# A change to a kernel

A Trainium2 kernel in raw Bass. Each change is traced through the code before it is run; then its result is given, and at the end why.

## The inputs

From the reference program:

~~~python
kernel_name = 'mk_vit_tower_cls_d1_tok_img768_r4_fcd72c'
~~~

The reference program's inputs, by name, type and shape:

~~~text
x: float32 [4, 3, 512, 192]
cls_tok: float32 [1, 1, 192]
L0_tok_freq_bands: float32 [6]
L0_tok_W: float32 [192, 6912]
L0_attn_w_qkv: float32 [192, 768]
L0_attn_temp: float32 [12, 1]
L0_attn_w_out: float32 [768, 192]
L0_attn_b_out: float32 [192]
L0_ffn_gate_w: float32 [8, 192]
L0_ffn_shared_gate: float32 [2, 768, 192]
L0_ffn_shared_up: float32 [2, 768, 192]
L0_ffn_shared_down: float32 [2, 192, 768]
L0_ffn_routed_gate: float32 [8, 768, 192]
L0_ffn_routed_up: float32 [8, 768, 192]
L0_ffn_routed_down: float32 [8, 192, 768]
~~~

## The kernel

This version passes the check below. Parts that the changes do not touch are left out, as marked.

~~~python
from contextlib import ExitStack, contextmanager
import numpy as np
import concourse.bass as bass
from concourse import mybir
F32 = mybir.dt.float32
F16 = mybir.dt.float16
I32 = mybir.dt.int32
U32 = mybir.dt.uint32
ALU = mybir.AluOpType
ACT = mybir.ActivationFunctionType
AX_X = mybir.AxisListType.X
B, SEQ, D = 4, 512, 192
P = 128
NX = B * SEQ
NT = NX // P + 1
CLS = NT - 1
T = NX + B
TPB = SEQ // P
KH = D // 2
BANDS = 6
VALS = 3 * D
XB = VALS // P
LEFT = VALS - XB * P
STEPS = XB * BANDS + BANDS // 2
HALF = NX // 2
HT_ = HALF // P
NH, DH = 12, 64
INNER = NH * DH
CH = INNER // P
HPC = P // DH
NE, NS = 8, 2
FF = 768
FC = FF // P
SLOT_TILES = (2 * T - NE) // P + NE
# ... lines 35 to 43 stand in the diff
COLS = 6
class Chain:
    def __init__(self, eng, sem):
        self.eng, self.sem, self.count, self.loops = eng, sem, 0, 0
    def __call__(self, ins):
        ins.then_inc(self.sem, 1)
# ... lines 50 to 52 left out
    def loop(self, trips, links):
        before = self.loops
        with self.eng.Fori(0, trips) as i:
            self.loops = before + i * links
            first = self.count
            yield i
            assert self.count == first + links, (self.count - first, links)
        self.loops = before
        self.count += links * (trips - 1)
def vit_tower(nc, x_t, freqs, w_tok, cls4, w_qkv, temp, w_out, b_out, gate_t, gu, sh_dn, ex_dn,
# ... lines 63 to 65 left out
    limit = nc.sbuf_base + nc.sbuf_bytes_remaining
    used = {}
    def at(name, shape, offset, dt=F32):
        size = -(-int(np.prod(shape[1:])) * (2 if dt == F16 else 4) // 32) * 32
        used[name] = nc.alloc_sbuf_tensor_at(name, shape, dt, offset=offset)
        assert offset + size <= limit, (name, offset + size, limit)
        return used[name], offset + size
    with ctx:
        o = base
        h_res, o = at("h_res", [P, NT, D], o)
        x16, _ = at("x16", [KH, 2, 2, T], o, F16)
        xn_t, o = at("xn_t", [KH, 2, T], o)
        ident, o = at("ident", [P, P], o)
        ones, o = at("ones", [P, P], o)
        tri, o = at("tri", [P, P], o)
# ... lines 81 to 84 left out
        gate_sb, o = at("gate_sb", [KH, 2, NE], o)
        iota_sb, o = at("iota_sb", [P, SLOT_TILES + NE], o)
        valid_sb, o = at("valid_sb", [P, NT], o)
        before, _ = at("before", [1, SLOT_TILES, NE], o)
        place, _ = at("place", [P, NT, NE], o)
        logit, o = at("logit", [P, NT, NE], o)
        mask, _ = at("mask", [P, NT, NE], o)
        score, o = at("score", [P, NT, NE], o)
        top, o = at("top", [P, NT, 8], o)
        total, _ = at("total", [P, NT, NE], o)
# ... lines 95 to 101 left out
        weight, o = at("weight", [P, 2, NT], o)
# ... lines 103 to 110 left out
        peak, o = at("peak", [P, 2], o)
        root, o = at("root", [P, 1], o)
# ... lines 113 to 143 stand in the diff
        scratch, o = at("scratch", [P, SEQ], o)
        w_out_b, o = at("w_out_b", [P, CH, D], o)
# ... lines 146 to 150 left out
        soft, o = at("soft", [NH, 4], o)
        dots, o = at("dots", [P, CH], o)
# ... lines 153 to 160 stand in the diff
        xn, _ = at("xn", [P, NT, D], xn_at)
        zeros, _ = at("zeros", [P, 4, D], xn_at)
        sh_dn_sb, sh16, sh_raw = [], [], []
        for i in range(NS):
            t_, o = at(f"sh_dn{i}", [P, FC, D], rest_at)
            sh_dn_sb.append(t_)
            sh_raw.append(at(f"sh_raw{i}", [KH, 2, 2 * FF], o + PIECE * 4)[0])
# ... lines 168 to 177 stand in the diff
        sx_t[0], o = at("sx_t0", [KH, 2, 2, P], o, F16)
# ... lines 179 to 191 stand in the diff
        def sem(name):
            return ctx.enter_context(nc.semaphore(name))
        s_const = sem("constants_loaded")
        s_x = [sem(f"x_{name}_loaded") for name in ("first_block", "half0", "half1")]
        s_wtok = [sem(f"w_tok_{name}_loaded") for name in ("first", "rest")]
# ... lines 197 to 204 left out
        s_used = sem("features_used")
# ... lines 206 to 212 left out
        s_xnt = sem("normalised_columns_ready")
        s_hb = sem("bias_added")
        s_q = sem("projection_ready")
        s_qe = sem("projection_evacuated")
        s_nl = sem("norm_weights_ready")
        s_lg = sem("logits_ready")
        s_mx = sem("logit_maximum_ready")
# ... lines 220 to 224 left out
        s_y = sem("attention_out_ready")
        s_ye = sem("attention_out_added")
        s_stage = [sem(f"weights_staged{i}") for i in range(2)]
        s_norm = sem("weight_norms_taken")
        s_peak = sem("weight_peak_ready")
        s_peakt = sem("weight_peak_moved")
# ... lines 231 to 237 stand in the diff
        s_mask = sem("mask_ready")
        s_cnt = sem("counts_ready")
# ... lines 240 to 242 left out
        s_shw = [sem(f"shared{i}_weights_loaded") for i in range(2)]
        s_exw = sem("expert_gate_up_loaded")
        s_exd = sem("expert_down_loaded")
        s_gu = sem("shared_gate_up_ready")
        s_silu = sem("shared_silu_ready")
        s_h = sem("shared_hidden_ready")
        s_dn = sem("shared_hidden_used")
        s_ya = sem("shared_out_added")
# ... lines 251 to 262 left out
        s_gat = [sem(f"rows_gathered{b}") for b in range(B + 1)]
        s_out = sem("out_stored")
        block = ctx.enter_context(nc.Block())
        def tile_rows(t):
            return P if t < CLS else B
        def columns(t):
            return slice(t * P, t * P + tile_rows(t))
        def tiles_of(group, last):
            own = [group * TPB + t for t in range(TPB)]
            return own + [CLS] if group == (B - 1 if last else 0) else own
# ... lines 273 to 279 stand in the diff
            return nc.vector.tensor_scalar(high, raw, w_up[0:KH], None, ALU.mult)
        def low_part(low, high, raw):
            return nc.vector.scalar_tensor_tensor(out=low, in0=raw, scalar=w_up[0:KH], in1=high, op0=ALU.mult, op1=ALU.subtract)
        @block.sync
        def _(sp):
# ... lines 285 to 309 left out
            for n in range(SLOT_TILES // 4):
                sp.dma_start(zero_rows[n], zeros[:]).then_inc(s_zeroed, 16)
            gu_flat = gu.rearrange("e k a n -> (e k a n)").rearrange("(p n) -> p n", p=P)
            for n in range(2):
                sp.dma_start(stage[:, n], gu_flat[:, n * NORM:(n + 1) * NORM]).then_inc(s_stage[n], 16)
            with sp.Fori(1, NORM_PIECES // 2) as i:
# ... lines 316 to 328 stand in the diff
            sp.wait_ge(s_ya, B + 2)
            sp.dma_start(sh_raw[1][:], gu[1]).then_inc(s_shw[1], 16)
            sp.dma_start(sh_dn_sb[1][:], sh_dn[1]).then_inc(s_shw[1], 16)
            with sp.Fori(0, SLOT_TILES // 2 - 1) as i:
                for n in range(2):
                    sp.wait_ge(s_xt, 2 * i + n + 1)
# ... lines 335 to 342 left out
        def _(pool):
            nc.gpsimd.memset(zeros[:], 0.0).then_inc(s_zero, 1)
            pool.wait_ge(s_attnw, 16 * 6)
            for g in range(B):
                pool.wait_ge(s_xn, g + 1)
# ... lines 348 to 353 stand in the diff
                    pool.wait_ge(s_xnt, NT + at_ + 1)
                    nc.gpsimd.tensor_tensor(x16[:, 1, :, columns(t)], cols_sb[:, at_ % COLS, :, 0:r], x16[:, 0, :, columns(t)],
                                            ALU.subtract).then_inc(s_xl, 1)
            pool.wait_ge(s_slot, 2)
            pool.wait_ge(s_zeroed, 16 * (SLOT_TILES // 4))
            for t in range(NT):
                r = tile_rows(t)
                for j in range(2):
# ... lines 362 to 377 stand in the diff
            for t in range(NT):
                r = tile_rows(t)
                for j in range(2):
                    nc.gpsimd.indirect_dma_start(
                        gat[0:r, j, t, :], None, slots_y,
                        bass.IndirectOffsetOnAxis(ap=slot[0:r, j, t:t + 1], axis=0)).then_inc(s_gat[t // TPB], 16)
        @block.scalar
        def _(act):
# ... lines 386 to 400 left out
            def deviations(n, group):
                act.wait_ge(s_var, n * B + group + 1)
                first, own = group * TPB, tiles_of(group, n == 1)
                ins = nc.scalar.activation(std[:, first:first + TPB], mean_var[:, first:first + TPB, 1], ACT.Sqrt, bias=eps_sb[:])
                if CLS in own:
                    ins = nc.scalar.activation(std[0:B, CLS:CLS + 1], mean_var[0:B, CLS, 1:2], ACT.Sqrt, bias=eps_sb[0:B])
                ins.then_inc(s_std, 1)
            def norm_columns(n, group):
                for j, t in enumerate(tiles_of(group, n == 1)):
                    r = tile_rows(t)
                    act.wait_ge(s_xnp, n * NT + order(n, group) + j + 1)
                    moved = ps[0:KH, bank(n, group, j), 0:2 * r].rearrange("p (k n) -> p k n", k=2)
                    if n == 0:
                        nc.scalar.copy(xn_t[:, :, columns(t)], moved).then_inc(s_xnt, 1)
                        continue
                    at_ = order(n, group) + j
                    if at_ >= COLS:
                        act.wait_ge(s_xl, at_ - COLS + 1)
                        act.wait_ge(s_rl, at_ - COLS + 1)
                    nc.scalar.mul(cols_sb[:, at_ % COLS, :, 0:r], moved, X_UP)
                    nc.scalar.mul(x16[:, 0, :, columns(t)], moved, X_UP).then_inc(s_xnt, 1)
# ... lines 422 to 455 left out
            norm_columns(0, 2)
            norm_columns(0, 3)
# ... lines 458 to 480 stand in the diff
                                     scale=gu_down[:]).then_inc(s_rs, 1)
            def hidden_columns(j, n):
                act.wait_ge(s_ht, j + 1)
                nc.scalar.copy(hid_t[n][:], ps[:, 6:8, :].rearrange("p a n -> p (a n)")[:, 0:FF].rearrange("p (c n) -> p c n", c=FC)).then_inc(s_hte, 1)
# ... lines 485 to 491 left out
            with act.Fori(1, SLOT_TILES // 2) as i:
                for n in range(2):
                    hidden_columns(2 * i + n - 1, 1 - n)
                    silu(2 * i + n, n)
                    store(2 * i + n - 1, 1 - n)
# ... lines 497 to 503 stand in the diff
            nc.vector.memset(half_pi[:], float(np.pi / 2))
            nc.vector.memset(eps_sb[:], EPS)
            nc.vector.memset(ones[:], 1.0).then_inc(s_used, RING)
            nc.vector.memset(std[:], 1.0).then_inc(s_feat, 2 * RING)
            nc.vector.memset(rstd[:], 1.0).then_inc(s_ye, 1)
# ... lines 509 to 534 left out
            def normalise(n, group):
                own = tiles_of(group, n == 1)
                dve.wait_ge(s_std, n * B + group + 1)
                first = group * TPB
                if CLS in own:
                    nc.vector.reciprocal(rstd[0:B, CLS:CLS + 1], std[0:B, CLS:CLS + 1])
                link(nc.vector.reciprocal(rstd[:, first:first + TPB], std[:, first:first + TPB]))
                for t in own:
                    r = tile_rows(t)
                    last = nc.vector.tensor_scalar(xn[0:r, t], h_res[0:r, t, :], mean_var[0:r, t, 0:1], rstd[0:r, t:t + 1],
                                                   ALU.subtract, ALU.mult)
                last.then_inc(s_xn, 1)
# ... lines 547 to 583 left out
            def norms(b):
                dve.wait_ge(s_qe, b * (CH + 1) + CH + 1)
                link(nc.vector.tensor_tensor(norm_sq[:], norm_sq[:], w_sq[:, bass.ds(b % 2, 1), :, SEQ].rearrange("p a c -> p (a c)"), ALU.add))
                link(nc.vector.tensor_scalar(norm_sq[:], norm_sq[:], 1e-24, None, ALU.max))
# ... lines 588 to 595 stand in the diff
                nc.vector.tensor_reduce(soft[:, 0:1], lg[:], AX_X, ALU.max, negate=True).then_inc(s_mx, 1)
                dve.wait_ge(s_exp, b + 1)
# ... lines 598 to 619 left out
            def attended(b):
                dve.wait_ge(s_y, b + 1)
                for t in range(TPB):
                    last = nc.vector.tensor_tensor(h_res[:, bass.ds(b * TPB + t, 1), :], y_tile(t).rearrange("p (a d) -> p a d", a=1),
                                                   h_res[:, bass.ds(b * TPB + t, 1), :], ALU.add)
                last.then_inc(s_ye, 1)
                dve.wait_ge(s_ye, b + 2)
                for t in range(TPB):
                    last = nc.vector.bn_stats(stats[:, bass.ds(b * TPB + t, 1)].rearrange("p a s -> p (a s)"),
                                              h_res[:, bass.ds(b * TPB + t, 1), :].rearrange("p a d -> p (a d)"))
                link(last)
            dve.wait_ge(s_hb, NT)
            norms(0)
            with link.loop(B - 1, 19 + 1) as b:
# ... lines 634 to 660 stand in the diff
            nc.vector.tensor_tensor(logit[:], lg_ps, over_experts(row[:, 0]), ALU.subtract).then_inc(s_rm, 1)
# ... lines 662 to 674 left out
            def picks():
# ... lines 676 to 683 left out
                for j in range(2):
                    last = nc.vector.tensor_tensor(weight[:, j], top[:, :, j], row[:, 0], ALU.mult)
                link(last)
# ... lines 687 to 693 stand in the diff
                link(last)
                link(nc.vector.tensor_tensor(place[:], total[:], place[:], ALU.subtract))
                link(nc.vector.tensor_tensor(place[:], place[:], in_tile, ALU.add))
                link(nc.vector.tensor_scalar(tiles_i[:], total[:, CLS], 1.0 / P, 0.5 - 0.5 / P, ALU.mult, ALU.add))
                link(nc.vector.tensor_copy(tiles_f[:, 0], tiles_i[:]))
                link(nc.vector.tensor_tensor_scan(tiles_f[:, 1], ones[:, 0:NE], tiles_f[:, 0], 0.0, ALU.mult, ALU.add))
                link(nc.vector.tensor_tensor(tiles_f[:, 2], tiles_f[:, 1], tiles_f[:, 0], ALU.subtract))
                link(nc.vector.tensor_scalar(tiles_f[:, 2], tiles_f[:, 2], float(P), None, ALU.mult))
            def slots():
# ... lines 703 to 708 left out
                link(nc.vector.tensor_tensor(before[:], tiles_f[0:1, 1:2].to_broadcast([1, SLOT_TILES, NE]),
# ... lines 710 to 761 stand in the diff
                moved = ps[0:KH, 3 * n, 0:2 * P].rearrange("p (k n) -> p k n", k=2)
                nc.vector.tensor_scalar(sx_t[n][:, 0], moved, X_UP, None, ALU.mult).then_inc(s_xte, 1)
                dve.wait_ge(s_xte, 2 * j + 1)
                nc.vector.scalar_tensor_tensor(out=sx_t[n][:, 1], in0=moved, scalar=X_UP, in1=sx_t[n][:, 0],
                                               op0=ALU.mult, op1=ALU.subtract).then_inc(s_xte, 1)
# ... lines 767 to 788 left out
            for n in range(2):
# ... lines 790 to 809 stand in the diff
            def tokens(step, r, w, first, last):
                for which in range(2):
                    pe.wait_ge(s_feat, 2 * RING + 2 * step + which + 1)
                    for j in range(HT_):
                        ins = mm(ps[:, j, 0:D], feat[r][:, which, j * P:(j + 1) * P], w(which),
# ... lines 815 to 817 left out
            for half in range(2):
# ... lines 819 to 826 left out
                with pe.Fori(1, XB) as c:
                    for k in range(BANDS):
                        tokens(half * STEPS + c * BANDS + k, k % RING,
                               lambda a: flat[:, bass.ds((c * BANDS + k) * 2 * D + a * D, D)], False, False)
# ... lines 831 to 842 stand in the diff
            def project(b, chunks):
                for c in chunks:
                    if c >= 2:
                        pe.wait_ge(s_qe, b * (CH + 1) + c - 1)
                    for k in range(2):
                        ins = mm(ps[:, c % 2, :], w_qkv_sb[:, k, c * P:(c + 1) * P], xn_t[:, k, bass.ds(b * SEQ, SEQ)],
# ... lines 849 to 856 left out
            def logits(b):
                pe.wait_ge(s_nl, b + 1)
                half_ = bass.ds(b % 2, 1)
                for c in range(CH):
                    mm(ps[0:NH, 3, :], norm_lhs[:, c], w_sq[:, half_, c, 0:SEQ], start=c == 0, stop=c == CH - 1)
# ... lines 862 to 870 stand in the diff
                    mm(ps[:, 6 + c % 2, :], spread_sb[:, c], pi[:, 0:SEQ], start=True, stop=True).then_inc(s_pb, 1)
            def attention_out(b):
                pe.wait_ge(s_wo, 2 * b + 2)
                pe.wait_ge(s_ye, b + 1)
                for c in range(CH):
                    for t in range(TPB):
                        ins = mm(y_tile(t), wp[:, c, t * P:(t + 1) * P], w_out_b[:, c], start=c == 0 and t % 2 == 0, stop=c == CH - 1,
                                 skip_group_check=True)
                ins.then_inc(s_y, 1)
# ... lines 880 to 895 left out
            with pe.Fori(0, B - 1) as b:
                logits(b)
                pe.wait_ge(s_qe, (b + 1) * (CH + 1))
                project(b + 1, range(CH // 2))
                spread_pi(b)
                project(b + 1, range(CH // 2, CH))
# ... lines 902 to 975 stand in the diff
            def slot_transposes(n, loads):
                pe.wait_ge(s_sxe[n], 16 * loads)
                for k in range(2):
                    ins = nc.tensor.transpose(ps[0:KH, 3 * n, k * P:(k + 1) * P], sx[:, n, k * KH:(k + 1) * KH], ident[:])
                ins.then_inc(s_xt, 1)
            def gate_up(n, e, parts):
# ... lines 982 to 989 stand in the diff
                pe.wait_ge(s_rh, j + 1)
                pe.wait_ge(s_rye, j + 1)
                for c in range(FC):
                    ins = nc.tensor.transpose(ps[:, 6 + c // 4, (c % 4) * P:(c % 4 + 1) * P], hid[:, n, c * P:(c + 1) * P], ident[:])
                ins.then_inc(s_ht, 1)
# ... lines 995 to 1016 left out
            last = SLOT_TILES - 1
            e = [expert_of(last - 1), expert_of(last)]
            routed(last, 1, e[1], e[0], None)
            hidden_transposes(last, 1)
# ... lines 1021 to 1030 stand in the diff
    full = w[:XB * P].reshape(XB, P, BANDS, 2, D).transpose(1, 0, 2, 3, 4).reshape(P, XB * BANDS, 2, D)
    left = w[XB * P:].reshape(LEFT, BANDS // 2, 2, 2, D).transpose(2, 0, 1, 3, 4).reshape(P, BANDS // 2, 2, D)
# ... lines 1033 to 1072 left out
~~~

## The check

Each version is built for the chip and then run in the instruction-level simulator with its race detector on. The run must end, and the outputs must be finite and agree with the reference within bounds. A version can fail by a data race, a semaphore race, a deadlock, NaN or inf, wrong values, a read of memory that it has not written, or a refusal by the build. The simulator fills memory that was never written with NaN and refuses most reads of bytes that still belong to an earlier tile.

## Change 1, to the kernel above

~~~diff
--- before.py
+++ after.py
@@ -35,9 +35,11 @@
 SLOTS = SLOT_TILES * P
 EPS = 1e-5
 RING = 3
+GU = 2 * 2 * FF
 PIECE = 512
-GU_PIECES = 2 * 2 * FF // PIECE
-GU = 2 * 2 * FF
+GU_PIECES = GU // PIECE
+ROW = 2 * FF
+PER_BLOCK = (2 * NE - 1) // (B - 1)
 X_UP = 4096.0
 NORM_PIECES = 2 * (XB - 1) * BANDS
 NORM = (NS + NE) * KH * GU // P // NORM_PIECES
@@ -113,31 +115,20 @@
         w_up, o = at("w_up", [P, 1], o)
         gu_down, o = at("gu_down", [P, 1], o)
         experts_at = o
-        down_at = experts_at + (NE * GU + PIECE) * 4
+        pad_at = experts_at + NE * GU * 4
+        down_at = pad_at + ROW * 4
         rest_at = down_at + NE * FC * D * 4
         o = experts_at
         x_sb, o = at("x_sb", [P, XB + 1, NX], o)
-        w_tok_sb, o = at("w_tok_sb", [P, STEPS, 2, D], o)
         feat = []
         for r in range(RING):
             t_, o = at(f"feat{r}", [P, 2, HALF], o)
             feat.append(t_)
         turns, o = at("turns", [P, HALF], o, I32)
         phase = []
-        for r in range(RING):
-            t_, o = at(f"phase{r}", [P, 2, HALF], o)
-            phase.append(t_)
-        freq_sb, o = at("freq_sb", [P, BANDS + BANDS // 2], o)
-        w_qkv_sb, o = at("w_qkv_sb", [KH, 2, INNER], o)
-        w_out_sb, o = at("w_out_sb", [P, CH, D], o)
-        heads_sb, o = at("heads_sb", [P, CH, NH], o)
-        spread_sb, o = at("spread_sb", [NH, CH, P], o)
-        temp_sb, o = at("temp_sb", [NH, 1], o)
-        bias_sb, o = at("bias_sb", [P, D], o)
-        stage, o = at("stage", [P, 2, NORM], o)
-        weight_norms, o = at("weight_norms", [P, NORM_PIECES], o)
-        assert o <= limit - NT * D * 4
-        o = experts_at
+        t_, phases_end = at("phase0", [P, 2, HALF], o)
+        phase.append(t_)
+        cols_sb, o = at("cols", [KH, COLS, 2, P], experts_at)
         w_sb, o = at("w_sb", [P, 2, CH, SEQ + 1], o)
         w_sq, o = at("w_sq", [P, 2, CH, SEQ + 1], o)
         wp, o = at("wp", [P, CH, SEQ + 1], o)
@@ -153,8 +144,24 @@
         cls_dots, o = at("cls_dots", [P, CH], o)
         neg_attn, o = at("neg_attn", [P, CH], o)
         wp_cls, o = at("wp_cls", [P, CH, B], o)
-        ex16 = nc.alloc_sbuf_tensor_at("ex16", [KH, NE * GU_PIECES * 2 * PIECE], F16, offset=experts_at)
-        ex_raw = nc.alloc_sbuf_tensor_at("ex_raw", [KH, NE, 2, 2 * FF], F32, offset=experts_at + PIECE * 4)
+        o = max(o, phases_end)
+        w_qkv_sb, o = at("w_qkv_sb", [KH, 2, INNER], o)
+        w_out_sb, o = at("w_out_sb", [P, CH, D], o)
+        heads_sb, o = at("heads_sb", [P, CH, NH], o)
+        spread_sb, o = at("spread_sb", [NH, CH, P], o)
+        temp_sb, o = at("temp_sb", [NH, 1], o)
+        bias_sb, o = at("bias_sb", [P, D], o)
+        assert o <= down_at
+        for r in range(1, RING):
+            t_, o = at(f"phase{r}", [P, 2, HALF], o)
+            phase.append(t_)
+        w_tok_sb, o = at("w_tok_sb", [P, STEPS, 2, D], o)
+        freq_sb, o = at("freq_sb", [P, BANDS + BANDS // 2], o)
+        stage, o = at("stage", [P, 2, NORM], o)
+        weight_norms, o = at("weight_norms", [P, NORM_PIECES], o)
+        assert o <= limit - NT * D * 4
+        ex16 = nc.alloc_sbuf_tensor_at("ex16", [KH, NE * GU * 2], F16, offset=experts_at)
+        ex_raw = nc.alloc_sbuf_tensor_at("ex_raw", [KH, NE, 2, 2 * FF], F32, offset=experts_at + ROW * 4)
         ex_dn_sb, o = at("ex_dn_sb", [P, NE, FC, D], down_at)
         assert o == rest_at
         xn_at = (limit - NT * D * 4) // 32 * 32
@@ -168,10 +175,8 @@
             t_, o = at(f"sh16_{i}", [KH, GU_PIECES, 2, PIECE], o, F16)
             sh16.append(t_)
         shared_end = o
-        cols_sb, _ = at("cols", [KH, COLS, 2, P], shared_end + PIECE * 4)
-        sh_silu, o = at("sh_silu", [P, 2, SEQ], o)
         sh_h, o = at("sh_h", [P, 2, SEQ], o)
-        assert o <= xn_at
+        assert max(o, shared_end + PIECE * 4) <= xn_at
         o = xn_at
         sx, o = at("sx", [P, 2, D], o)
         sx_t = [None, None]
@@ -179,13 +184,12 @@
         sx_t[1], o = at("sx_t1", [KH, 2, 2, P], o, F16)
         hid, o = at("hid", [P, 2, FF], o)
         sy, o = at("sy", [P, 2, D], o)
-        o = shared_end + PIECE * 4
+        o = pad_at
         hid_t = [None, None]
         hid_t[0], o = at("hid_t0", [P, FC, P], o)
         hid_t[1], o = at("hid_t1", [P, FC, P], o)
-        assert o <= xn_at
+        assert o <= down_at
         o = experts_at
-        sh_silu1, o = at("sh_silu1", [P, 2, SEQ], o)
         sh_h1, o = at("sh_h1", [P, 2, SEQ], o)
         gat, o = at("gat", [P, 2, NT, D], o)
         ps = ctx.enter_context(nc.psum_tensor("ps", [P, 8, 512], F32))
@@ -231,7 +235,8 @@
         s_root = sem("weight_root_ready")
         s_xl = sem("low_columns_ready")
         s_split = [sem(f"shared{i}_weights_split") for i in range(NS)]
-        s_exsplit = sem("expert_weights_split")
+        s_exhigh = sem("expert_high_parts_ready")
+        s_exlow = sem("expert_low_parts_ready")
         s_rl = sem("router_logits_ready")
         s_rm = sem("router_maximum_taken")
         s_re = sem("router_exp_ready")
@@ -273,7 +278,11 @@
         def order(n, group):
             return group * TPB + (group > 0 and n == 0)
         def bank(n, group, j):
-            return 4 + (order(n, group) + j) % 4
+            return 4 + (order(0, group) + j) % 4 if n == 0 else (order(1, group) + j) % 2
+        TRANSPOSED = (4, 2)
+        CLASS_UNIT = B * FC
+        def unit(s, b, c):
+            return s * (CLASS_UNIT + 1) + b * FC + c
         def y_tile(t, r=P):
             return ps[0:r, 4 + t // 2, (t % 2) * D:(t % 2 + 1) * D]
         def high_part(high, raw):
@@ -316,13 +325,14 @@
                 for n in range(2):
                     sp.wait_ge(s_norm, 2 * i + n - 1)
                     sp.dma_start(stage[:, n], gu_flat[:, bass.ds((2 * i + n) * NORM, NORM)]).then_inc(s_stage[n], 16)
-            sp.wait_ge(s_ye, B + 2)
+            sp.wait_ge(s_used, 2 * STEPS + RING)
             sp.dma_start(sh_raw[0][:], gu[0]).then_inc(s_shw[0], 16)
             sp.dma_start(sh_dn_sb[0][:], sh_dn[0]).then_inc(s_shw[0], 16)
             for e in range(NE):
+                sp.dma_start(ex_dn_sb[:, e], ex_dn[e]).then_inc(s_exd, 16)
+            sp.wait_ge(s_ye, B + 2)
+            for e in range(NE):
                 sp.dma_start(ex_raw[:, e], gu[NS + e]).then_inc(s_exw, 16)
-            for e in range(NE):
-                sp.dma_start(ex_dn_sb[:, e], ex_dn[e]).then_inc(s_exd, 16)
             sp.wait_ge(s_scat, 16 * 2 * NT)
             for n in range(2):
                 sp.dma_start(sx[:, n], slots_x[n * P:(n + 1) * P, :]).then_inc(s_sxe[n], 16)
@@ -348,6 +358,19 @@
                 for t in tiles_of(g, False):
                     r = tile_rows(t)
                     nc.gpsimd.tensor_tensor(h_res[0:r, t], h_res[0:r, t], bias_sb[0:r, :], ALU.add).then_inc(s_hb, 1)
+            def split_shared(i):
+                pool.wait_ge(s_shw[i], 32)
+                flat_raw = sh_raw[i][:].rearrange("p k n -> p (k n)")
+                for p in range(GU_PIECES):
+                    raw, (high, low) = flat_raw[:, p * PIECE:(p + 1) * PIECE], (sh16[i][:, p, 0], sh16[i][:, p, 1])
+                    nc.gpsimd.tensor_scalar(raw, raw, w_up[0:KH], None, ALU.mult).then_inc(s_split[i], 1)
+                    pool.wait_ge(s_split[i], 3 * p + 1)
+                    nc.gpsimd.tensor_copy(high, raw).then_inc(s_split[i], 1)
+                    pool.wait_ge(s_split[i], 3 * p + 2)
+                    nc.gpsimd.tensor_tensor(low, raw, high, ALU.subtract).then_inc(s_split[i], 1)
+                    pool.wait_ge(s_split[i], 3 * p + 3)
+            pool.wait_ge(s_nl, 1)
+            split_shared(0)
             for g in range(B):
                 for j, t in enumerate(tiles_of(g, True)):
                     at_, r = order(1, g) + j, tile_rows(t)
@@ -362,16 +385,7 @@
                     nc.gpsimd.indirect_dma_start(
                         slots_x, bass.IndirectOffsetOnAxis(ap=slot[0:r, j, t:t + 1], axis=0),
                         xn[0:r, t, :], None).then_inc(s_scat, 16)
-            pool.wait_ge(s_shw[1], 32)
-            flat_raw = sh_raw[1][:].rearrange("p k n -> p (k n)")
-            for p in range(GU_PIECES):
-                raw, (high, low) = flat_raw[:, p * PIECE:(p + 1) * PIECE], (sh16[1][:, p, 0], sh16[1][:, p, 1])
-                nc.gpsimd.tensor_scalar(raw, raw, w_up[0:KH], None, ALU.mult).then_inc(s_split[1], 1)
-                pool.wait_ge(s_split[1], 3 * p + 1)
-                nc.gpsimd.tensor_copy(high, raw).then_inc(s_split[1], 1)
-                pool.wait_ge(s_split[1], 3 * p + 2)
-                nc.gpsimd.tensor_tensor(low, raw, high, ALU.subtract).then_inc(s_split[1], 1)
-                pool.wait_ge(s_split[1], 3 * p + 3)
+            split_shared(1)
             for n in range(2):
                 pool.wait_ge(s_rst[n], 16 * (SLOT_TILES // 2))
             pool.wait_ge(s_ry, SLOT_TILES)
@@ -458,23 +472,38 @@
             with act.Fori(0, B - 1) as b:
                 exponentials(b)
                 attention_columns(b + 1)
+            for g in range(B - 1):
+                deviations(1, g)
             exponentials(B - 1)
-            for g in range(B):
-                deviations(1, g)
-                if g >= 1:
-                    norm_columns(1, g - 1)
+            for g in range(B - 1):
+                norm_columns(1, g)
+            deviations(1, B - 1)
             norm_columns(1, B - 1)
             act.wait_ge(s_rm, 1)
             nc.scalar.activation(score[:], logit[:], ACT.Exp, scale=1.0 / X_UP).then_inc(s_re, 1)
-            def shared(s, silu):
-                def block_(first, n):
-                    for c in range(FC):
-                        act.wait_ge(s_gu, first + c + 1)
-                        nc.scalar.activation(silu[:, c % 2, 0:n], ps[:, 2 * (c % 2), 0:n], ACT.Silu, scale=gu_down[:]).then_inc(s_silu, 1)
-                with act.Fori(0, B) as b:
-                    block_((s * (B + 1) + b) * FC, SEQ)
-                block_((s * (B + 1) + B) * FC, B)
-            shared(0, sh_silu)
+            def silu_chunk(u, c, hidden):
+                act.wait_ge(s_gu, u + 1)
+                act.wait_ge(s_dn, u + 1)
+                nc.scalar.activation(hidden[:, c % 2], ps[:, 2 * (c % 2), :], ACT.Silu, scale=gu_down[:]).then_inc(s_silu, 1)
+            def silu_class(u, hidden):
+                act.wait_ge(s_gu, u + 1)
+                act.wait_ge(s_dn, u + 1)
+                nc.scalar.activation(hidden[:, 0, 0:FC * B], ps[:, 0, 0:FC * B], ACT.Silu, scale=gu_down[:]).then_inc(s_silu, 1)
+            raw_flat = ex_raw[:].rearrange("p e k n -> p (e k n)")
+            def high_part(p):
+                act.wait_ge(s_exlow, p)
+                nc.scalar.activation(ex16[:, bass.ds(p * (2 * ROW), ROW)], raw_flat[:, bass.ds(p * ROW, ROW)], ACT.Copy,
+                                     scale=w_up[0:KH]).then_inc(s_exhigh, 1)
+            for c in range(FC):
+                silu_chunk(unit(0, 0, c), c, sh_h)
+            act.wait_ge(s_exw, 16 * NE)
+            with act.Fori(1, B) as b:
+                for c in range(FC):
+                    silu_chunk(unit(0, b, c), c, sh_h)
+                    if c < PER_BLOCK:
+                        high_part((b - 1) * PER_BLOCK + c)
+            high_part(2 * NE - 1)
+            silu_class(CLASS_UNIT, sh_h)
             def silu(j, n):
                 act.wait_ge(s_rg, j + 1)
                 nc.scalar.activation(hid[:, n, :], ps[:, 3 * n:3 * n + 3, :].rearrange("p a n -> p (a n)")[:, 0:FF], ACT.Silu,
@@ -497,7 +526,10 @@
             hidden_columns(SLOT_TILES - 1, 1)
             store(SLOT_TILES - 1, 1)
             act.wait_ge(s_ry, SLOT_TILES)
-            shared(1, sh_silu1)
+            with act.Fori(0, B) as b:
+                for c in range(FC):
+                    silu_chunk(unit(1, b, c), c, sh_h1)
+            silu_class(unit(1, B, 0), sh_h1)
         @block.vector
         def _(dve):
             link = Chain(dve, s_dchain)
@@ -588,8 +620,9 @@
                 link(nc.vector.reciprocal(inv_sq[:], norm_sq[:]))
                 nc.vector.tensor_tensor(norm_lhs[:], heads_sb[:], inv_sq[:].rearrange("p (c a) -> p c a", a=1).to_broadcast([P, CH, NH]),
                                         ALU.mult).then_inc(s_nl, 1)
-            def attend(b):
+            def attend(b, meanwhile=lambda: None):
                 w = w_sb[:, bass.ds(b % 2, 1)].rearrange("p a c n -> p (a c) n")
+                meanwhile()
                 dve.wait_ge(s_lg, b + 1)
                 nc.vector.tensor_scalar(lg[:, 0:SEQ], ps[0:NH, 3, :], temp_sb[:], None, ALU.mult)
                 link(nc.vector.tensor_scalar(lg[:, SEQ:SEQ + 1], ps[0:NH, 2, 32:33], temp_sb[:], None, ALU.mult))
@@ -634,27 +667,20 @@
                 attend(b)
                 norms(b + 1)
                 attended(b)
-            attend(B - 1)
-            attended(B - 1)
             for g in range(B - 1):
                 deviation_inputs(1, g)
+            def second_norms():
+                for g in range(B - 1):
+                    normalise(1, g)
+            attend(B - 1, second_norms)
+            attended(B - 1)
             dve.wait_ge(s_y, B + 1)
-            nc.vector.tensor_tensor(h_res[0:B, CLS, :], ps[0:B, 0, 0:D], h_res[0:B, CLS, :], ALU.add).then_inc(s_ye, 1)
+            nc.vector.tensor_tensor(h_res[0:B, CLS, :], ps[0:B, 6, 0:D], h_res[0:B, CLS, :], ALU.add).then_inc(s_ye, 1)
             dve.wait_ge(s_ye, B + 2)
             deviation_inputs(1, B - 1)
-            for g in range(B):
-                normalise(1, g)
-            dve.wait_ge(s_shw[0], 32)
-            flat_raw = sh_raw[0][:].rearrange("p k n -> p (k n)")
-            for p in range(GU_PIECES):
-                raw, (high, low) = flat_raw[:, p * PIECE:(p + 1) * PIECE], (sh16[0][:, p, 0], sh16[0][:, p, 1])
-                link(high_part(high, raw))
-                last = low_part(low, high, raw)
-                if p < GU_PIECES - 1:
-                    link(last)
-            last.then_inc(s_split[0], 1)
+            normalise(1, B - 1)
             dve.wait_ge(s_rl, NT)
-            lg_ps = ps[:, 3, 0:NT * NE].rearrange("p (t e) -> p t e", e=NE)
+            lg_ps = ps[:, 2, 0:NT * NE].rearrange("p (t e) -> p t e", e=NE)
             def over_experts(x):
                 return x.rearrange("p (t a) -> p t a", a=1).to_broadcast([P, NT, NE])
             link(nc.vector.tensor_reduce(row[:, 0], lg_ps, AX_X, ALU.max))
@@ -687,7 +713,7 @@
             def places():
                 dve.wait_ge(s_cnt, 1)
                 in_tile = ps[:, 6, 0:NT * NE].rearrange("p (t e) -> p t e", e=NE)
-                of_tile = ps[:, 7, 0:NT * NE].rearrange("p (t e) -> p t e", e=NE)
+                of_tile = ps[:, 6, NT * NE:2 * NT * NE].rearrange("p (t e) -> p t e", e=NE)
                 link(nc.vector.tensor_copy(place[:], of_tile))
                 for e in range(NE):
                     last = nc.vector.tensor_tensor_scan(total[:, :, e], ones[:, 0:NT], place[:, :, e], 0.0, ALU.mult, ALU.add)
@@ -710,52 +736,51 @@
                                              iota_sb[0:1, 0:SLOT_TILES].rearrange("p (t a) -> p t a", a=1).to_broadcast([1, SLOT_TILES, NE]), ALU.is_le))
                 link(nc.vector.tensor_reduce(expert_f[:], before[:], AX_X, ALU.add))
                 nc.vector.tensor_scalar(expert_i[:], expert_f[:], float(NE - 1), None, ALU.min).then_inc(s_te, 1)
-            def hidden_chunk(nth, c, n, silu, hidden):
-                dve.wait_ge(s_silu, nth * FC + c + 1)
-                dve.wait_ge(s_dn, nth * FC + c + 1)
-                nc.vector.scalar_tensor_tensor(out=hidden[:, c % 2, 0:n], in0=ps[:, 2 * (c % 2) + 1, 0:n], scalar=gu_down[:],
-                                               in1=silu[:, c % 2, 0:n], op0=ALU.mult, op1=ALU.mult).then_inc(s_h, 1)
-            def shared_out(nth, b, own):
-                dve.wait_ge(s_dn, nth * FC + FC + 2)
-                for t in range(own):
-                    if own == 1:
-                        h, y = h_res[0:B, CLS, :], y_tile(0, B)
-                    else:
-                        h, y = h_res[:, bass.ds(b * TPB + t, 1), :], y_tile(t).rearrange("p (a d) -> p a d", a=1)
-                    last = nc.vector.scalar_tensor_tensor(out=h, in0=y, scalar=1.0 / NS, in1=h, op0=ALU.mult, op1=ALU.add)
+            def low_part(p):
+                dve.wait_ge(s_exhigh, p + 1)
+                nc.vector.scalar_tensor_tensor(out=ex16[:, bass.ds(p * (2 * ROW) + ROW, ROW)], in0=raw_flat[:, bass.ds(p * ROW, ROW)],
+                                               scalar=w_up[0:KH], in1=ex16[:, bass.ds(p * (2 * ROW), ROW)],
+                                               op0=ALU.mult, op1=ALU.subtract).then_inc(s_exlow, 1)
+            def hidden_chunk(u, c, hidden):
+                dve.wait_ge(s_silu, u + 1)
+                nc.vector.scalar_tensor_tensor(out=hidden[:, c % 2], in0=ps[:, 2 * (c % 2) + 1, :], scalar=gu_down[:],
+                                               in1=hidden[:, c % 2], op0=ALU.mult, op1=ALU.mult).then_inc(s_h, 1)
+            def hidden_class(u, hidden):
+                dve.wait_ge(s_silu, u + 1)
+                nc.vector.scalar_tensor_tensor(out=hidden[:, 0, 0:FC * B], in0=ps[:, 1, 0:FC * B], scalar=gu_down[:],
+                                               in1=hidden[:, 0, 0:FC * B], op0=ALU.mult, op1=ALU.mult).then_inc(s_h, 1)
+            def shared_out(s, b):
+                dve.wait_ge(s_dn, unit(s, b, FC) + 2)
+                for t in range(TPB):
+                    h = h_res[:, bass.ds(b * TPB + t, 1), :]
+                    last = nc.vector.scalar_tensor_tensor(out=h, in0=y_tile(t).rearrange("p (a d) -> p a d", a=1), scalar=1.0 / NS, in1=h,
+                                                          op0=ALU.mult, op1=ALU.add)
                 last.then_inc(s_ya, 1)
+            def shared_out_class(s):
+                dve.wait_ge(s_dn, unit(s, B, 0) + 3)
+                nc.vector.scalar_tensor_tensor(out=h_res[0:B, CLS, :], in0=ps[0:B, 2, 0:D], scalar=1.0 / NS, in1=h_res[0:B, CLS, :],
+                                               op0=ALU.mult, op1=ALU.add).then_inc(s_ya, 1)
+            raw_flat = ex_raw[:].rearrange("p e k n -> p (e k n)")
             for c in range(FC):
-                hidden_chunk(0, c, SEQ, sh_silu, sh_h)
+                hidden_chunk(c, c, sh_h)
                 if c == 0:
                     best_scores()
                 if c == 1:
                     best_experts()
                 if c == 2:
                     picks()
-                if c == 4:
-                    places()
-            shared_out(0, 0, TPB)
+            shared_out(0, 0)
+            places()
             slots()
-            raw_flat = ex_raw[:].rearrange("p e k n -> p (e k n)")
-            per_block = NE * GU_PIECES // (B - 1)
-            dve.wait_ge(s_exw, 16 * NE)
-            with link.loop(B - 1, 2 * per_block - 1) as i:
+            with dve.Fori(1, B) as b:
                 for c in range(FC):
-                    hidden_chunk(i + 1, c, SEQ, sh_silu, sh_h)
-                    for p in range(c * per_block // FC, (c + 1) * per_block // FC):
-                        at_ = i * (per_block * PIECE) + p * PIECE
-                        raw = raw_flat[:, bass.ds(at_, PIECE)]
-                        high, low = ex16[:, bass.ds(at_ * 2, PIECE)], ex16[:, bass.ds(at_ * 2 + PIECE, PIECE)]
-                        link(high_part(high, raw))
-                        last = low_part(low, high, raw)
-                        if p < per_block - 1:
-                            link(last)
-                last.then_inc(s_exsplit, 1)
-                dve.wait_ge(s_exsplit, i + 1)
-                shared_out(i + 1, i + 1, TPB)
-            for c in range(FC):
-                hidden_chunk(B, c, B, sh_silu, sh_h)
-            shared_out(B, 0, 1)
+                    hidden_chunk(unit(0, b, c), c, sh_h)
+                    if c < PER_BLOCK:
+                        low_part((b - 1) * PER_BLOCK + c)
+                shared_out(0, b)
+            low_part(2 * NE - 1)
+            hidden_class(CLASS_UNIT, sh_h)
+            shared_out_class(0)
             dve.wait_ge(s_scat, 16 * 2 * NT)
             def slot_columns(j, n):
                 dve.wait_ge(s_xt, j + 1)
@@ -790,20 +815,26 @@
                 dve.wait_ge(s_rst[n], 16 * (SLOT_TILES // 2 - 1))
                 routed_out(SLOT_TILES - 2 + n, n)
             dve.wait_ge(s_ry, SLOT_TILES)
-            for b in range(B + 1):
-                own = [b * TPB + t for t in range(TPB)] if b < B else [CLS]
-                n = SEQ if b < B else B
+            def combine(b, own, j):
+                if j == 0:
+                    dve.wait_ge(s_gat[b], 16 * 2 * len(own))
+                for t in own:
+                    r = tile_rows(t)
+                    last = nc.vector.scalar_tensor_tensor(out=h_res[0:r, t], in0=gat[0:r, j, t], scalar=weight[0:r, j, t:t + 1],
+                                                          in1=h_res[0:r, t], op0=ALU.mult, op1=ALU.add)
+                link(last)
+            for b in range(B):
+                own = [b * TPB + t for t in range(TPB)]
                 for c in range(FC):
-                    hidden_chunk(B + 1 + b, c, n, sh_silu1, sh_h1)
-                    if c == 2:
-                        dve.wait_ge(s_gat[b], 16 * 2 * len(own))
+                    hidden_chunk(unit(1, b, c), c, sh_h1)
                     if c in (2, 4):
-                        for t in own:
-                            r, j = tile_rows(t), c // 2 - 1
-                            last = nc.vector.scalar_tensor_tensor(out=h_res[0:r, t], in0=gat[0:r, j, t], scalar=weight[0:r, j, t:t + 1],
-                                                                  in1=h_res[0:r, t], op0=ALU.mult, op1=ALU.add)
-                        link(last)
-                shared_out(B + 1 + b, b, len(own))
+                        combine(b, own, c // 2 - 1)
+                if b == B - 1:
+                    combine(B, [CLS], 0)
+                    combine(B, [CLS], 1)
+                shared_out(1, b)
+            hidden_class(unit(1, B, 0), sh_h1)
+            shared_out_class(1)
         @block.tensor
         def _(pe):
             mm = nc.tensor.matmul
@@ -831,12 +862,12 @@
                 for k in range(BANDS // 2):
                     s = XB * BANDS + k
                     tokens(half * STEPS + s, k % RING, lambda a: w_tok_sb[:, s, a], False, k == BANDS // 2 - 1)
-            def transposed_tokens(n, group):
+            def transposed_tokens(n, group, part=slice(None)):
                 pe.wait_ge(s_xn, n * B + group + 1)
-                for j, t in enumerate(tiles_of(group, n == 1)):
+                for j, t in list(enumerate(tiles_of(group, n == 1)))[part]:
                     r, at_ = tile_rows(t), order(n, group) + j
-                    if at_ >= 4:
-                        pe.wait_ge(s_xnt, n * NT + at_ - 3)
+                    if at_ >= TRANSPOSED[n]:
+                        pe.wait_ge(s_xnt, n * NT + at_ - TRANSPOSED[n] + 1)
                     for k in range(2):
                         ins = nc.tensor.transpose(ps[0:KH, bank(n, group, j), k * r:(k + 1) * r], xn[0:r, t, k * KH:(k + 1) * KH], ident[0:r, 0:r])
                     ins.then_inc(s_xnp, 1)
@@ -862,9 +893,9 @@
                 for c in range(CH):
                     ins = mm(ps[0:NH, 2, 32:33], norm_lhs[:, c], w_sq[:, half_, c, SEQ:SEQ + 1], start=c == 0, stop=c == CH - 1)
                 ins.then_inc(s_lg, 1)
-            def spread_pi(b):
+            def spread_pi(b, chunks=range(CH)):
                 pe.wait_ge(s_pi, b + 1)
-                for c in range(CH):
+                for c in chunks:
                     if c >= 2:
                         pe.wait_ge(s_pbe, b * CH + c - 1)
                     mm(ps[:, 3, 2 * c:2 * c + 2], spread_sb[:, c], pi[:, SEQ:SEQ + 2], start=True, stop=True)
@@ -902,74 +933,89 @@
                 pe.wait_ge(s_mx, b + 1)
                 project_class(b + 1)
                 attention_out(b)
-            logits(B - 1)
-            spread_pi(B - 1)
-            attention_out(B - 1)
-            for c in range(CH):
-                ins = mm(ps[0:B, 0, 0:D], wp_cls[:, c], w_out_sb[:, c], start=c == 0, stop=c == CH - 1)
-            ins.then_inc(s_y, 1)
             def router_logits(group):
                 own = tiles_of(group, True)
                 pe.wait_ge(s_xnt, NT + order(1, group) + len(own))
                 for t in own:
                     r = tile_rows(t)
                     for k in range(2):
-                        ins = mm(ps[0:r, 3, t * NE:(t + 1) * NE], cols_sb[:, t % COLS, k, 0:r],
+                        ins = mm(ps[0:r, 2, t * NE:(t + 1) * NE], cols_sb[:, t % COLS, k, 0:r],
                                  gate_sb[:, k], start=k == 0, stop=k == 1)
                     ins.then_inc(s_rl, 1)
-            pe.wait_ge(s_ye, B + 2)
+            logits(B - 1)
+            pe.wait_ge(s_qe, B * (CH + 1))
             transposed_tokens(1, 0)
-            for g in range(1, B):
-                transposed_tokens(1, g)
-                router_logits(g - 1)
+            for c in range(CH):
+                spread_pi(B - 1, [c])
+                transposed_tokens(1, 1 + c // TPB, slice(c % TPB, c % TPB + 1))
+            pe.wait_ge(s_mx, B)
+            router_logits(0)
+            transposed_tokens(1, 2, slice(CH - TPB, TPB))
+            router_logits(1)
+            attention_out(B - 1)
+            for c in range(CH):
+                ins = mm(ps[0:B, 6, 0:D], wp_cls[:, c], w_out_sb[:, c], start=c == 0, stop=c == CH - 1)
+            ins.then_inc(s_y, 1)
+            router_logits(2)
+            transposed_tokens(1, B - 1)
             router_logits(B - 1)
-            def shared_gate_up(nth, c, s, tok, n):
+            def gate_up_products(s, c, u, tok, out):
+                piece, at_ = divmod(u * FF + c * P, PIECE)
+                for k in range(2):
+                    for w, x in ((0, 0), (0, 1), (1, 0)):
+                        ins = mm(out, sh16[s][:, k * (GU_PIECES // 2) + piece, w, at_:at_ + P], x16[:, x, k, tok],
+                                 start=k == w == x == 0, stop=k == w == 1)
+                return ins
+            def shared_gate_up(s, b, c, tok):
                 if c >= 2:
-                    pe.wait_ge(s_h, nth * FC + c - 1)
+                    pe.wait_ge(s_h, unit(s, b, c) - 1)
                 for u in range(2):
-                    piece, at_ = divmod(u * FF + c * P, PIECE)
-                    for k in range(2):
-                        for w, x in ((0, 0), (0, 1), (1, 0)):
-                            ins = mm(ps[:, 2 * (c % 2) + u, 0:n], sh16[s][:, k * (GU_PIECES // 2) + piece, w, at_:at_ + P],
-                                     x16[:, x, k, tok], start=k == w == x == 0, stop=k == w == 1)
+                    ins = gate_up_products(s, c, u, tok, ps[:, 2 * (c % 2) + u, :])
                 ins.then_inc(s_gu, 1)
-            def shared_down(nth, c, s, n, hidden):
-                pe.wait_ge(s_h, nth * FC + c + 1)
+            def shared_down(s, b, c, hidden):
+                pe.wait_ge(s_h, unit(s, b, c) + 1)
                 if c == 0:
-                    pe.wait_ge(s_ya, nth + 1)
-                for t in range(-(-n // P)):
-                    r = min(P, n - t * P)
-                    ins = mm(y_tile(t, r), hidden[:, c % 2, t * P:t * P + r], sh_dn_sb[s][:, c], start=c == 0 and t % 2 == 0, stop=c == FC - 1,
+                    pe.wait_ge(s_ya, s * (B + 1) + b + 1)
+                for t in range(TPB):
+                    ins = mm(y_tile(t), hidden[:, c % 2, t * P:(t + 1) * P], sh_dn_sb[s][:, c], start=c == 0 and t % 2 == 0, stop=c == FC - 1,
                              skip_group_check=True)
                 ins.then_inc(s_dn, 1)
-            def shared_block(nth, s, tok, n, hidden):
-                shared_gate_up(nth, 0, s, tok, n)
+            def shared_block(s, b, hidden):
+                tok = bass.ds(b * SEQ, SEQ)
+                pe.wait_ge(s_h, unit(s, b, 0))
+                shared_gate_up(s, b, 0, tok)
                 for c in range(1, FC):
-                    shared_gate_up(nth, c, s, tok, n)
-                    shared_down(nth, c - 1, s, n, hidden)
-                shared_down(nth, FC - 1, s, n, hidden)
-            pe.wait_ge(s_split[0], 1)
+                    shared_gate_up(s, b, c, tok)
+                    shared_down(s, b, c - 1, hidden)
+                shared_down(s, b, FC - 1, hidden)
+            def shared_class(s, hidden):
+                for u in range(2):
+                    for c in range(FC):
+                        ins = gate_up_products(s, c, u, slice(NX, T), ps[:, u, c * B:(c + 1) * B])
+                ins.then_inc(s_gu, 1)
+                pe.wait_ge(s_h, unit(s, B, 0) + 1)
+                for c in range(FC):
+                    ins = mm(ps[0:B, 2, 0:D], hidden[:, 0, c * B:(c + 1) * B], sh_dn_sb[s][:, c], start=c == 0, stop=c == FC - 1)
+                ins.then_inc(s_dn, 1)
+            pe.wait_ge(s_split[0], 3 * GU_PIECES)
             pe.wait_ge(s_xl, NT)
-            shared_gate_up(0, 0, 0, slice(0, SEQ), SEQ)
+            shared_gate_up(0, 0, 0, slice(0, SEQ))
             pe.wait_ge(s_rm, 1)
             for c in range(1, FC):
-                shared_gate_up(0, c, 0, slice(0, SEQ), SEQ)
-                shared_down(0, c - 1, 0, SEQ, sh_h)
-                if c == 4:
-                    pe.wait_ge(s_mask, 1)
-                    masks = mask[:].rearrange("p t e -> p (t e)")
-                    mm(ps[:, 6, 0:NT * NE], tri[:], masks, start=True, stop=True)
-                    mm(ps[:, 7, 0:NT * NE], ones[:], masks, start=True, stop=True).then_inc(s_cnt, 1)
-            shared_down(0, FC - 1, 0, SEQ, sh_h)
+                shared_gate_up(0, 0, c, slice(0, SEQ))
+                shared_down(0, 0, c - 1, sh_h)
+            pe.wait_ge(s_mask, 1)
+            masks = mask[:].rearrange("p t e -> p (t e)")
+            mm(ps[:, 6, 0:NT * NE], tri[:], masks, start=True, stop=True)
+            mm(ps[:, 6, NT * NE:2 * NT * NE], ones[:], masks, start=True, stop=True).then_inc(s_cnt, 1)
+            shared_down(0, 0, FC - 1, sh_h)
             with pe.Fori(1, B) as b:
-                pe.wait_ge(s_h, b * FC)
-                shared_block(b, 0, bass.ds(b * SEQ, SEQ), SEQ, sh_h)
-            pe.wait_ge(s_h, B * FC)
-            shared_block(B, 0, slice(NX, T), B, sh_h)
+                shared_block(0, b, sh_h)
+            shared_class(0, sh_h)
             pe.wait_ge(s_ya, B + 2)
             pe.wait_ge(s_te, 1)
             pe.wait_ge(s_exd, 16 * NE)
-            pe.wait_ge(s_exsplit, B - 1)
+            pe.wait_ge(s_exlow, 2 * NE)
             dn_flat = ex_dn_sb[:].rearrange("p e c d -> p (e c d)")
             def expert_of(j):
                 return pe.value_load(expert_i[0:1, bass.ds(j, 1)], min_val=0, max_val=NE - 1)
@@ -982,8 +1028,8 @@
                 for q in parts:
                     for k in range(2):
                         for x, w in ((0, 0), (0, 1), (1, 0)):
-                            at_ = ((k * (GU_PIECES // 2) + q) * 2 + w) * PIECE
-                            ins = mm(ps[:, 3 * n + q, :], sx_t[n][:, x, k], ex16[:, bass.ds(e * (2 * GU) + at_, PIECE)],
+                            at_ = (k * 2 + w) * ROW + q * 512
+                            ins = mm(ps[:, 3 * n + q, :], sx_t[n][:, x, k], ex16[:, bass.ds(e * (2 * GU) + at_, 512)],
                                      start=k == w == x == 0, stop=k == x == 1)
                 return ins
             def hidden_transposes(j, n):
@@ -1021,10 +1067,8 @@
             down(last, 1, e[1])
             pe.wait_ge(s_split[1], 3 * GU_PIECES)
             with pe.Fori(0, B) as b:
-                pe.wait_ge(s_h, (B + 1 + b) * FC)
-                shared_block(B + 1 + b, 1, bass.ds(b * SEQ, SEQ), SEQ, sh_h1)
-            pe.wait_ge(s_h, (2 * B + 1) * FC)
-            shared_block(2 * B + 1, 1, slice(NX, T), B, sh_h1)
+                shared_block(1, b, sh_h1)
+            shared_class(1, sh_h1)
 def _layouts(i):
     f = i["L0_tok_freq_bands"]
     w = i["L0_tok_W"].reshape(D, VALS, 2, BANDS).transpose(1, 3, 2, 0)
~~~

### Trace

1. The diff in order.
 - Constants: `ROW` 1536, `PER_BLOCK` 5, `GU_PIECES` 6.
 - SBUF: `pad_at`/`down_at` move; `cols_sb` goes to `experts_at`; `phase1`, `phase2`, `w_tok_sb`, `stage` and `weight_norms` go past `down_at`; `ex16`/`ex_raw` are offset by one `ROW`; the silu buffers go; `hid_t` goes to `pad_at`.
 - Semaphores: `s_exsplit` becomes `s_exhigh`/`s_exlow`.
 - Helpers: `bank` gives banks 0 and 1 for n=1; `TRANSPOSED = (4, 2)`; `unit` numbers chunks.
 - SP: shared and down weights load after `s_used`, `ex_raw` after `s_ye`.
 - Pool: `split_shared(0)` is added before the low columns.
 - ACT: deviations and columns are reordered; silu writes into `hidden`; `high_part` is new.
 - DVE: second norms go inside `attend`; router logits come from bank 2; `low_part`, class-unit code and `combine` are new.
 - PE: `transposed_tokens` takes a slice; transposes are interleaved with `spread_pi`; router logits are reordered; class products are batched.

2. Sizes: B=4, TPB=4, NT=17, CH=6, FC=6, COLS=6. Experts take 8·3072·4 = 98304 bytes and the pad 6144, so `down_at` is +104448 and `rest_at` +141312. `x_sb` 40960, feats 24576, turns 4096 and phase0 8192 end at +77824, with about 15 KB of constants above; the code asserts `o <= down_at`. Part of that chain is left out, so its total cannot be formed.

3. Does the early SP load overwrite live bytes? `ex_dn_sb` covers phase1, phase2 and part of `w_tok_sb`. `sh_dn0` and `sh_raw0` end at `rest_at`+18944; `w_tok_sb` ends at +20992 there and `stage` begins at +21056, so `stage` is untouched. `sp.wait_ge(s_used, 2 * STEPS + RING)` asks for 57 = 3 initial + 54 steps, which is every use of the features and `w_tok_sb`. The increment itself stands in left-out lines; with one per step this closes.

4. In-place expert split: raw row p sits at (p+1)·6144 and `ex16` pair p at p·6144, the bytes of raw row p−1. `act.wait_ge(s_exlow, p)` makes high p follow low p−1. Trips b=1,2,3 give p 0–4, 5–9, 10–14; `high_part(2 * NE - 1)` gives 15. Row 0 covers `cols_sb`, whose PE and Pool readers precede the `s_gu` that ACT waited for (`pe.wait_ge(s_xl, NT)`). Ordered.

5. Chunk counting: `s_dn` starts at 2, as the earlier `nth*FC+c+1` wait implies. Unit 0 waits for 1, unit 12 for 13 (units 0–10 down), class unit 24 for 25 (units 0–22 down). `shared_out_class(0)` waits for 24+3 = 27 = 2+25. `s_ya` reaches 6 after the class, matching `B + 2`. Consistent.

6. Router logits in bank 2 against the class logit in the same bank: DVE reads `ps[0:NH, 2, 32:33]` before the reduction that raises `s_mx`, and `pe.wait_ge(s_mx, B)` stands ahead of `router_logits(0)`. The first gate/up into bank 2 follows `pe.wait_ge(s_rm, 1)`. The bank conflict the Trainium skill warns of for a PE write against another engine's read of one bank does not arise here.

7. `x16` aliases `xn_t`. The new early writes to `x16` follow `s_xnp` from transposes issued after `pe.wait_ge(s_qe, B * (CH + 1))`, so all projections have finished reading. That closes it.

8. Now the new PE order at the end of attention, by hand. `transposed_tokens(1, 0)` issues tiles 0–3. The loop `for c in range(CH)` then issues, after each spread, group `1 + c // TPB`, slice `c % TPB`: c=0..3 give tiles 4–7, c=4 gives tile 8, c=5 gives tile 9. Only after the loop come `pe.wait_ge(s_mx, B)` and `router_logits(0)`.

9. The PE wait: `pe.wait_ge(s_xnt, n * NT + at_ - TRANSPOSED[n] + 1)`. n=0 leaves `s_xnt` at 17, then each n=1 tile adds one.
 - Tile 2 waits for 18 (tile 0 copied).
 - Tile 4 waits for 20 (tiles 0–2).
 - Tile 7 waits for 23 (tiles 0–5).
 - Tile 8, `order(1, 2) + 0 = 8`, waits for 17+8−2+1 = 24 (tiles 0–6 copied).

10. What does ACT need for tile 6? `norm_columns` is unchanged: `if at_ >= COLS:` then `act.wait_ge(s_xl, at_ - COLS + 1)` and `act.wait_ge(s_rl, at_ - COLS + 1)`. For `at_`=6 that is `s_rl >= 1`. Tiles 0–5 pass without it. The `s_xl` half closes: Pool subtracts tile 0 once `s_xnt` is 18 and `split_shared(0)` is over.

11. Who raises `s_rl`? The only printed increment is `ins.then_inc(s_rl, 1)` in `router_logits`, once per tile. Could an initial increment hide in the left-out memsets? DVE waits `s_rl, NT` for all 17 tiles, and the ring guard for tile 6 asks for 1, the release of tile 0; both counts fit a start of zero.

12. So PE at c=4 waits for `s_xnt` 24; ACT at tile 6 waits for `s_rl` 1; that increment belongs to `router_logits(0)`, later on the same PE stream. The skill says PE's reordering only pulls weight loads ahead while matmuls keep program order, so the router matmul cannot pass. Does anything break the cycle? `s_xnt` for n=1 comes only from ACT's second multiply, which follows the blocked wait in ACT's own order. The old order did not meet this: it issued `router_logits(0)` right after group 1, and four banks let tile 7 wait only for tile 3. The slot ring of 6 with 2 banks allows transposes up to tile 7 before the first router matmul; the new order asks for tiles 8 and 9.

13. Is something earlier stuck? DVE's `second_norms` needs `s_std`, raised by ACT's `deviations(1, g)` placed before `exponentials(B - 1)`; no cycle there. Who evacuates the spread lies in left-out lines. The first spreads either proceed to the wait of step 12 or stop sooner in the same manner.

14. Remaining places: `hid_t` at `pad_at` holds the last raw row, freed by `pe.wait_ge(s_exlow, 2 * NE)`. `sh_h` overlaps the tail of `sh_raw1`, loaded only after `s_ya` 6. Class products in one bank run one whole group after another.

15. Weighing: the cycle of steps 9–12 does not depend on timing, since every schedule reaches tile 8 before the first router logits. No other fault was found ahead of it. The forecast is a hang: PE in the c=4 transposes, ACT in the tile 6 columns, and Pool and DVE behind them.

Verdict before the run: it deadlocks (chance of passing: 3 in 100).

### Result

The version failed with a data race.

~~~text
RaceCondition: Single-core race (core 0)
WRITE(sh_raw0_127) without proper synchronization with prior op READ(weight_norms_120) which is DVE instruction #202, but this WRITE is only synchronized with DVE instructions through #201. The current op is SDMA packets on HWDGE queue of SP (qSPDynamicHW) engines 0,1,2,3,4,5,6,7,8,9,10,11,12,13,14,15 (#71 on engine 0).
Prior Instruction I-1875 : DVE TensorReduce wait:S[weight_norms_taken]>=36 out=[dt.float32@peak_83_set:[[2, 128], [1, 1]]] in=[dt.float32@weight_norms_120_set:[[36, 128], [1, 36]]] op=AluOpType.max axis=AxisListType.X  update:S[weight_peak_ready]++1
Current Instruction I-209 :  SP DMACopy wait:S[features_used]>=57 out=[dt.float32@sh_raw0_127_set:[[3072, 96], [1, 3072]]] in=[dt.float32@gu_set:[[3072, 96], [1, 3072]]] queue=qSPDynamicHW mode=Copy oob_is_err=True cce_op=AluOpType.bypass single_packet=False ant_dge_precooked=True  update:S[shared0_weights_loaded]+=16
~~~

## Trying a fix

The SP load into `sh_raw0`, waiting for `s_used` 57, overwrites `weight_norms` before DVE instruction #202, the `peak` reduction, is known finished; synchronisation reaches only #201. Step 3 started the chain at `down_at`, but the code only asserts `o <= down_at`, so `phase1` follows `bias_sb`. At `down_at`, `weight_norms` would begin at `rest_at`+26176 and `sh_raw0` end at +18944; the overlap means over 7232 bytes of slack, so `stage` overlaps too. The early wait set it off. It needs the reduction's own `s_peak`: that reduction waits for all 36 norms, likely covering `stage` as well, and the load stays early. Separately, steps 9 to 12 hold: tile 8 waits for a release by the later `router_logits(0)`. That call must precede chunk 4's transposes.

~~~diff
--- before.py
+++ after.py
@@ -327,4 +327,5 @@
                     sp.dma_start(stage[:, n], gu_flat[:, bass.ds((2 * i + n) * NORM, NORM)]).then_inc(s_stage[n], 16)
             sp.wait_ge(s_used, 2 * STEPS + RING)
+            sp.wait_ge(s_peak, 1)
             sp.dma_start(sh_raw[0][:], gu[0]).then_inc(s_shw[0], 16)
             sp.dma_start(sh_dn_sb[0][:], sh_dn[0]).then_inc(s_shw[0], 16)
@@ -948,7 +949,8 @@
             for c in range(CH):
                 spread_pi(B - 1, [c])
+                if c == TPB:
+                    pe.wait_ge(s_mx, B)
+                    router_logits(0)
                 transposed_tokens(1, 1 + c // TPB, slice(c % TPB, c % TPB + 1))
-            pe.wait_ge(s_mx, B)
-            router_logits(0)
             transposed_tokens(1, 2, slice(CH - TPB, TPB))
             router_logits(1)
~~~

The reduction raises `s_peak` itself, so the load follows its read. All stage loads stand earlier on SP, so this wait should close no cycle. `router_logits(0)` needs `s_xnt` 21, which tiles 0 to 3 give, and raises `s_rl` to 4, enough for tiles 6 to 9. Bank 2 stays guarded by `s_mx`. The left-out code that evacuates the spreads, and other reused bytes, remain the risk; passing is somewhat likelier than not. Chance of passing: 62 in 100.

The patched version passed the check.

The patched version passed, though it was not run on a chip. `sp.wait_ge(s_peak, 1)` cures the race: it orders the load after the reduction that reads the bytes. The `sh_dn_sb[0]` and `ex_dn_sb` loads behind it now wait too, though their bytes lie below `stage` and do not need it. The message shows the reduction waiting for `weight_norms_taken` 36, and SP waits on that count before it reloads `stage`. The increments stand in left-out lines, but the passing run reported no race on `stage`. Neither hunk was tested alone, so the failing order's hang is not proven by a run.

## Why change 1 failed

An early load must be ordered, by its own wait or an earlier one, after the compute engines' last read and write of the bytes it shares with older buffers. `s_used` counts uses of the features and does not cover the reduction that reads the weight norms; SP's staging waits on `s_norm` end at 34. Before the change the late `sp.wait_ge(s_ye, B + 2)` protected these bytes.

For the second fault, the rule is that a wait must not depend on an increment that stands later on the same engine's stream. Before the change `router_logits(g - 1)` came right after group g's transposes.

The first fault alone is a hazard on a chip too: the Trainium skill calls unsynchronised access to the same memory a real hazard, and on partitions 0 to 95 the reduction could read gate/up weights of shared expert 0 instead of norms. Not run.

The trace in hindsight. Step 3 went wrong in taking an asserted upper bound as the address. The loop `t_, o = at(f"phase{r}", [P, 2, HALF], o)` continues from the `o` that `bias_sb` leaves. The printed lower bound, `phases_end` at +77824 plus 14912 bytes up to `bias_sb`, gives +92736. From there `stage` could begin as low as `rest_at`+9344, inside `sh_raw0`. The step then checked only the uses of the features and `w_tok_sb`, and never asked which wait orders the `weight_norms` reader. Step 1 made the same slip in saying that `phase1` goes past `down_at`.

Steps 9 to 12 describe a second fault that the printed lines support. The run stopped at the race, so that hang was not seen. The patched version does not have it: `router_logits(0)` now stands between the c=4 spread and the c=4 transposes. Step 15 was wrong to find no earlier fault. Step 4 names the wrong bytes in one place: pair 0 of `ex16`, not raw row 0, covers `cols_sb`; its argument for the order stands.

To carry over. When a DMA load is moved to an earlier wait, place its target and the older buffers from the allocator's running offset, not from an asserted upper bound, and check that the load is still ordered after the last read and write of every buffer sharing those bytes.
